# A change to a kernel

A Trainium2 kernel in Tile. Each change is traced through the code before it is run; then its result is given, and at the end why.

## The inputs

From the reference program:

~~~python
kernel_name = 'mk_decoder_preln_d1_seqx_r4_682b52'
~~~

The reference program's inputs, by name, type and shape:

~~~text
x: float32 [8, 512, 256]
ctx_1024: float32 [8, 64, 256]
mask_BxSxS2_if1: int32 [8, 512, 64]
L0_attn_w_qkv: float32 [768, 256]
L0_attn_w_out: float32 [256, 256]
L0_xattn_Wq: float32 [256, 256]
L0_xattn_bq: float32 [256]
L0_xattn_Wk: float32 [256, 256]
L0_xattn_bk: float32 [256]
L0_xattn_Wv: float32 [256, 256]
L0_xattn_bv: float32 [256]
L0_xattn_Wo: float32 [256, 256]
L0_xattn_bo: float32 [256]
L0_ffn_Wqkv: float32 [768, 256]
L0_ffn_bqkv: float32 [768]
L0_ffn_Wo: float32 [256, 256]
L0_ffn_bo: float32 [256]
L0_ffn_g1: float32 [256]
L0_ffn_be1: float32 [256]
L0_ffn_g2: float32 [256]
L0_ffn_be2: float32 [256]
L0_ffn_Wg: float32 [8, 256]
L0_ffn_W1: float32 [8, 256, 1024]
L0_ffn_b1: float32 [8, 1024]
L0_ffn_W2: float32 [8, 1024, 256]
L0_ffn_b2: float32 [8, 256]
~~~

## The kernel

This version passes the check below. Parts that the changes do not touch are left out, as marked.

~~~python
# ... lines 1 to 10 stand in the diff
PSUM = bass.MemoryType.PSUM
B, S, D = 8, 512, 256
P = 128
NC = S // P
H, HD = 16, 16
NKC = 64
PRE = 16
FH, FHD = 4, 64
E, DF = 8, 1024
NFC = DF // P
GP = P // B
NG = 4
NBLK = S // (GP * NG)
EPS = 1e-5
NEG = -1e30
NGRP = S // GP
NT = (B * S + E * (P - 1)) // P
ROW = 2 * D + 1
# ... lines 29 to 43 stand in the diff
    nc.sync.dma_start(cst, a["consts"])
    ident = cst[:, C_ID : C_ID + P]
    blk = cst[:, C_BM : C_BM + P]
    mask_e = cst[:, C_MISC : C_MISC + 1]
    mask_o = cst[:, C_MISC + 1 : C_MISC + 2]
    upto_q = const.tile([P, P], I32, name="upto_q")
    nc.vector.tensor_copy(upto_q, cst[:, C_TRI : C_TRI + P])
    upto_k = cst[:, C_TRI + P : C_TRI + 2 * P]
    nhalf = const.tile([P, NG], F32, name="nhalf")
# ... lines 53 to 58 left out
        t = pool.tile([P, n], F32, name="col_" + name)
        nc.sync.dma_start(t, ap.rearrange("(c p) -> p c", p=P), allow_slow_non_contiguous=True)
        return t
    def weights(pool, name):
        n = a[name].shape[1]
# ... lines 64 to 85 stand in the diff
                nc.vector.tensor_copy(dst[:, hf, :], ps.rearrange("p i t -> p (i t)"))
            else:
                nc.scalar.copy(dst[:, hf, :], ps.rearrange("p i t -> p (i t)"))
    def project(ps, w, o0, xT):
        for k in range(2):
            nc.tensor.matmul(ps, w[:, k, o0 : o0 + P], xT[:, k, :], start=k == 0, stop=k == 1)
    def project_rows(ps, w, o0, xT, t0):
        for k in range(2):
            nc.tensor.matmul(
                ps, xT[:, k, t0 : t0 + P], w[:, k, o0 : o0 + D], start=k == 0, stop=k == 1
# ... lines 96 to 116 stand in the diff
        xwo = weights(wp, "xwo")
        xbk = col(wp, a["xbk"], 2, "xbk")
# ... lines 119 to 135 stand in the diff
                for k in range(2):
                    nc.tensor.matmul(
                        ps[r * 64 : (r + 1) * 64, :D],
                        ctxT[:, k, b * NKC : (b + 1) * NKC],
                        xwv[:, k, :],
# ... lines 141 to 143 left out
            for r in range(2):
                rows = slice(r * 64, (r + 1) * 64)
                nc.vector.tensor_tensor(
                    vc[rows, b, :, r * HD : (r + 1) * HD],
                    ps[rows, :D].rearrange("p (j d) -> p j d", d=2 * HD)[:, :, r * HD : (r + 1) * HD],
                    xbv[rows].rearrange("p (j d) -> p j d", d=2 * HD)[:, :, r * HD : (r + 1) * HD],
                    ALU.add,
                )
        vzs = []
# ... lines 153 to 171 stand in the diff
                ps = ps_m.tile([P, 2, D], F32, tag="m")
                for i in range(2):
                    project_rows(ps[:, i, :], wqkv, 2 * D, xT, (2 * c2 + i) * P)
# ... lines 175 to 184 stand in the diff
                    nc.tensor.matmul(
                        ps[:, hf, :],
                        cst[:PRE, C_REP : C_REP + P],
                        vz[:PRE, 0, r, hf * P : (hf + 1) * P],
                        start=r == 0,
                        stop=r == 1,
                    )
                nc.vector.tensor_tensor(
                    kg[:, hf, :].rearrange("p (j r k) -> p j r k", r=2, k=PRE),
                    kz[:, hf, :, :PRE].unsqueeze(1).to_broadcast([P, 4, 2, PRE]),
                    blk.rearrange("p (j r k) -> p j r k", r=2, k=PRE),
                    ALU.mult,
                )
# ... lines 198 to 228 stand in the diff
            for jj in range(2):
                s4 = s[:, 4 * jj : 4 * jj + 4, :P].rearrange("p (j r) k -> p j r k", r=2)
                if c == 0:
                    nc.vector.tensor_tensor(
                        s4,
                        ps[jj][:, :, :, 0, :],
                        cst[:, C_CUR : C_CUR + P].unsqueeze(1).unsqueeze(1).to_broadcast([P, 2, 2, P]),
                        ALU.add,
                    )
                else:
                    nc.scalar.copy(s4, ps[jj][:, :, :, 0, :])
                    nc.vector.copy_predicated(
                        s4,
                        upto_q.unsqueeze(1).unsqueeze(1).to_broadcast([P, 2, 2, P]),
# ... lines 243 to 256 stand in the diff
                    s[:PRE, :, :PRE],
                    s[:PRE, :, :PRE],
                    cst[:PRE, C_CUR : C_CUR + PRE].unsqueeze(1).to_broadcast([PRE, 8, PRE]),
                    ALU.add,
# ... lines 261 to 266 stand in the diff
                    s[:, h, :nk],
                    s[:, h, :nk],
                    AF.Exp,
# ... lines 270 to 284 stand in the diff
                    nc.vector.tensor_copy(pT[:, hs, :], pt)
                else:
                    nc.scalar.copy(pT[:, hs, :], pt)
                if c:
                    nc.gpsimd.tensor_tensor(
                        pc[:, hs, :],
                        pT[:, hs, :],
# ... lines 292 to 423 stand in the diff
    fbqkv = col(wp, a["fbqkv"][: 2 * D], 4, "fbqkv")
    fbv = wp.tile([P, D], F32, name="fbv")
    nc.sync.dma_start(fbv, a["fbqkv"][2 * D :].partition_broadcast(P))
    fbo = row_bcast(wp, "fbo")
    g1, be1, g2, be2 = (row_bcast(wp, n) for n in ("g1", "be1", "g2", "be2"))
    wg = weights(wp, "wg")
    w2 = wp.tile([P, E, NFC, D], F32, name="w2")
    for e in range(E):
        nc.gpsimd.dma_start(w2[:, e], a["W2"][e].rearrange("(c p) d -> p c d", p=P))
    fx = ctx.enter_context(tc.tile_pool(name="fx", bufs=2))
    fs = ctx.enter_context(tc.tile_pool(name="fs", bufs=2))
    fh = ctx.enter_context(tc.tile_pool(name="fh", bufs=10))
    ws = ctx.enter_context(tc.tile_pool(name="ws", bufs=3))
    mo = ctx.enter_context(tc.tile_pool(name="mo", bufs=2))
    tb = []
    for i in range(3):
        tb.append(wp.tile([P, ROW], F32, name=f"tb{i}"))
        nc.gpsimd.memset(tb[i], 0.0)
    ones = wp.tile([P, P], F32, name="ones")
    nc.gpsimd.memset(ones, 1.0)
    seen = wp.tile([P, E], F32, name="seen0")
    nc.gpsimd.memset(seen, 0.0)
    def over_tiles(row):
        return row.unsqueeze(1).to_broadcast([P, NG, D])
    for n in range(NBLK):
        x2 = fx.tile([P, NG, D], F32, tag="x2", name=f"x2_{n}")
        for g in range(NG):
            p0 = (n * NG + g) * GP
            nc.sync.dma_start(x2[:, g, :], x2d[:, p0 : p0 + GP, :])
        yr = fx.tile([P, NG, ROW], F32, tag="y", name=f"y_{n}")
# ... lines 454 to 460 stand in the diff
            ps = ps_f.tile([P, 512], F32, tag="a")
            project(ps, fwqkv, hf * P, xT)
            t = fh.tile([P, 512], F32, tag="h")
            nc.vector.tensor_scalar(t, ps, fbqkv[:, hf : hf + 1], 0.125, ALU.add, ALU.mult)
            qT.append(t)
            ps = ps_f.tile([P, 512], F32, tag="a")
            project(ps, fwqkv, D + hf * P, xT)
            t = fh.tile([P, 512], F32, tag="h")
            nc.scalar.activation(t, ps, AF.Identity, bias=fbqkv[:, 2 + hf : 3 + hf])
            kT.append(t)
        vs = []
        for gg in range(NG // 2):
            ps = ps_m.tile([P, 2, D], F32, tag="m")
            for i in range(2):
                project_rows(ps[:, i, :], fwqkv, 2 * D, xT, (2 * gg + i) * P)
            t = fh.tile([P, 2, D], F32, tag="h")
            nc.vector.tensor_tensor(t, ps, fbv.unsqueeze(1).to_broadcast([P, 2, D]), ALU.add)
            vs.append(t)
        for g in range(NG):
            t0 = g * P
            s = fs.tile([P, FH, P], F32, tag="s")
            s4 = s.rearrange("p (f r) t -> p f r t", r=2)
            for r in range(2):
                rows = slice(64 * r, 64 * r + 64)
                ps = ps_f.tile([P, 2, P], F32, tag="a")
                for hf in range(2):
                    nc.tensor.matmul(
                        ps[:, hf, :],
                        qT[hf][rows, t0 : t0 + P],
                        kT[hf][rows, t0 : t0 + P],
# ... lines 491 to 493 left out
                nc.vector.tensor_tensor(
                    s4[:, :, r, :],
                    ps,
                    cst[:, C_FM : C_FM + P].unsqueeze(1).to_broadcast([P, 2, P]),
                    ALU.add,
                )
            nm = small.tile([P, FH], F32, tag="fnm")
            nc.vector.tensor_reduce(nm, s, AX.X, ALU.max, negate=True)
            sm = small.tile([P, FH], F32, tag="fsm")
            for h in range(FH):
                nc.scalar.activation(
                    s[:, h, :], s[:, h, :], AF.Exp, bias=nm[:, h : h + 1], accum_out=sm[:, h : h + 1]
# ... lines 506 to 512 stand in the diff
            nc.scalar.copy(pT, pt)
            av = ps_m.tile([P, 2, P], F32, tag="m")
            for h in range(FH):
                hf, r = divmod(h, 2)
                nc.tensor.matmul(
                    av[64 * r : 64 * r + 64, hf, :],
                    vs[g // 2][:, g % 2, h * FHD : (h + 1) * FHD],
                    pT[:, h, :],
# ... lines 521 to 523 left out
            oT = fs.tile([P, 2, P], F32, tag="oT")
            nc.vector.tensor_copy(oT, av)
            ps = ps_m.tile([P, D], F32, tag="m")
            project_rows(ps, fwo, 0, oT, 0)
            nc.vector.tensor_tensor(y[:, g, :], ps, y[:, g, :], ALU.add)
        layernorm(y, y)
        nc.gpsimd.tensor_tensor(y, y, over_tiles(g1), ALU.mult)
        nc.gpsimd.tensor_tensor(y, y, over_tiles(be1), ALU.add)
        nc.gpsimd.tensor_tensor(yr[:, :, D : 2 * D], x2, over_tiles(be2), ALU.add)
        nc.vector.tensor_copy(
# ... lines 534 to 540 stand in the diff
                nc.tensor.matmul(
                    ps[:, g, :], yT[:, k, g * P : (g + 1) * P], wg[:, k, :], start=k == 0, stop=k == 1
                )
        lg = small.tile([P, NG, E], F32, tag="lg")
        nc.vector.tensor_copy(lg, ps)
        top = small.tile([P, NG], F32, tag="top")
        mk = small.tile([P, NG, E], F32, tag="emk")
        for i in range(2):
            nc.vector.tensor_reduce(top, lg, AX.X, ALU.max)
            nc.vector.tensor_tensor(
                mk, lg, top.unsqueeze(2).to_broadcast([P, NG, E]), ALU.is_equal
            )
# ... lines 553 to 559 stand in the diff
            )
            nc.tensor.matmul(pr[:, g, :], ones, seen, start=False, stop=True)
            nseen = small.tile([P, E], F32, tag="seen", name=f"seen{n}_{g}")
            nc.vector.tensor_tensor(nseen, seen, mk[:, g, :], ALU.add)
            seen = nseen
        rk = small.tile([P, NG, E], F32, tag="rk")
        nc.vector.tensor_tensor(
            rk, pr, cst[:, C_E4 : C_E4 + E].unsqueeze(1).to_broadcast([P, NG, E]), ALU.add
        )
        nc.vector.tensor_tensor(rk, rk, mk, ALU.mult)
        slot = small.tile([P, NG], F32, tag="slot")
        nc.vector.tensor_reduce(slot, rk, AX.X, ALU.add)
        sloti = small.tile([P, NG], I32, tag="sloti")
        nc.vector.tensor_copy(sloti, slot)
        for g in range(NG):
            nc.gpsimd.indirect_dma_start(
                out=rows_d,
                out_offset=bass.IndirectOffsetOnAxis(ap=sloti[:, g : g + 1], axis=0),
# ... lines 578 to 584 stand in the diff
    def by_pairs(n, m, name):
        return wp.tile([P, n, m], F32, name=name)
    t8 = by_pairs(E, NGRP, "t8")
    nc.vector.tensor_tensor(
        t8,
        cnt.unsqueeze(2).to_broadcast([P, E, NGRP]),
        cst[:, C_128 : C_128 + NGRP].unsqueeze(1).to_broadcast([P, E, NGRP]),
        ALU.is_gt,
    )
    nt = wp.tile([P, E], F32, name="nt")
    nc.vector.tensor_reduce(nt, t8, AX.X, ALU.add)
    sc = by_pairs(E, E, "sc")
    nc.vector.tensor_tensor(
        sc,
        nt.unsqueeze(1).to_broadcast([P, E, E]),
        cst[:, C_SCAN : C_SCAN + E * E].rearrange("p (a b) -> p a b", b=E),
        ALU.mult,
    )
    first = wp.tile([P, E], F32, name="first")
    nc.vector.tensor_reduce(first, sc, AX.X, ALU.add)
    last = wp.tile([P, E], F32, name="last")
    nc.vector.tensor_tensor(last, first, nt, ALU.add)
    tiles = cst[:, C_TILE : C_TILE + NT].unsqueeze(2).to_broadcast([P, NT, E])
    own = by_pairs(NT, E, "own")
    nc.vector.tensor_tensor(own, tiles, first.unsqueeze(1).to_broadcast([P, NT, E]), ALU.is_ge)
# ... lines 610 to 630 left out
    nc.vector.tensor_tensor(tmp8, own, off.unsqueeze(1).to_broadcast([P, NT, E]), ALU.mult)
    src = wp.tile([P, NT], F32, name="src")
    nc.vector.tensor_reduce(src, tmp8, AX.X, ALU.add)
    nc.vector.tensor_tensor(src, src, pos, ALU.add)
    nc.vector.tensor_tensor(src, src, void, ALU.add)
    srci = wp.tile([P, NT], I32, name="srci")
    nc.vector.tensor_copy(srci, src)
    for i in range(NT):
# ... lines 639 to 645 left out
        nc.sync.dma_start(
            b2, a["b2"][bass.ds(e_sp, 1)].to_broadcast([P, D])
        )
        t = tb[i % len(tb)]
        nc.gpsimd.indirect_dma_start(
            out=t.bitcast(I32),
            out_offset=None,
            in_=rows_d,
            in_offset=bass.IndirectOffsetOnAxis(ap=srci[:, i : i + 1], axis=0),
            bounds_check=E * B * S - 1,
            oob_is_err=False,
# ... lines 657 to 663 stand in the diff
        nc.vector.tensor_copy(tT, pt)
        h = mo.tile([P, NFC, P], F32, tag="h")
        for f4 in range(2):
            ps = ps_f.tile([P, 4, P], F32, tag="a")
# ... lines 668 to 673 left out
            for j in range(4):
# ... lines 675 to 677 left out
                else:
                    nc.vector.tensor_scalar(h[:, f, :], ps[:, j, :], b1[:, f : f + 1], 0.0, ALU.add, ALU.max)
        ps = ps_m.tile([P, D], F32, tag="m")
# ... lines 681 to 685 left out
        nc.gpsimd.tensor_tensor(r, t[:, :D], b2, ALU.add)
        nc.vector.tensor_tensor(r, ps, r, ALU.add)
# ... lines 688 to 697 left out
        nc.gpsimd.indirect_dma_start(
# ... lines 699 to 702 left out
            bounds_check=B * S - 1,
            oob_is_err=False,
        )
def _constants():
    import numpy as np
    i = np.arange(P)
    c = np.zeros((P, C_N), np.float32)
    c[:, C_ID : C_ID + P] = np.eye(P)
    far = np.float32(NEG)
    cur = np.where(i[None, :] <= i[:, None], 0, far)
# ... lines 713 to 716 left out
    c[:, C_BM : C_BM + P] = i[:, None] // HD == i[None, :] // HD
    c[:, C_FM : C_FM + P] = np.where(i[:, None] % GP == i[None, :] % GP, 0, far)
    c[:PRE, C_REP : C_REP + P] = i[:PRE, None] == i[None, :] % PRE
    c[:, C_REV : C_REV + E] = np.arange(E, 0, -1)
    c[:, C_LT : C_LT + P] = i[:, None] < i[None, :]
    c[:, C_TOK : C_TOK + NGRP] = (i // GP * S + i % GP)[:, None] + GP * np.arange(NGRP)
    c[:, C_POS : C_POS + NT] = i[:, None] + P * np.arange(NT)
    c[:, C_TILE : C_TILE + NT] = np.arange(NT)
# ... lines 725 to 730 stand in the diff
def build(nc, arrays):
    args = {
        name: nc.dram_tensor(f"in_{name}", v.shape, mybir.dt.from_np(v.dtype), kind="ExternalInput").ap()
        for name, v in arrays.items()
    }
    out = nc.dram_tensor("out_0", (B, S, D), F32, kind="ExternalOutput").ap()
    with tile.TileContext(nc) as tc:
        decoder_kernel(tc, args, out)
def layout(i):
    import numpy as np
    def t(name):
        return np.ascontiguousarray(np.asarray(i[name]).T)
    def v(name):
        return np.ascontiguousarray(np.asarray(i[name]))
    return {
# ... lines 746 to 751 stand in the diff
        "xwq": t("L0_xattn_Wq"),
        "xbq": v("L0_xattn_bq"),
        "xwk": t("L0_xattn_Wk"),
        "xbk": v("L0_xattn_bk"),
        "xwv": t("L0_xattn_Wv"),
        "xbv": v("L0_xattn_bv"),
        "xwo": t("L0_xattn_Wo"),
# ... lines 759 to 769 left out
        "b1": np.ascontiguousarray(v("L0_ffn_b1").reshape(E, NFC, P).transpose(0, 2, 1)),
# ... lines 771 to 773 left out
def kernel(**inputs):
    import concourse.bacc as bacc
    from concourse.bass_utils import run_bass_kernel_spmd
# ... lines 777 to 781 left out
~~~

## The check

Each version is built for the chip and then run in the instruction-level simulator with its race detector on. The run must end, and the outputs must be finite and agree with the reference within bounds. A version can fail by a data race, a semaphore race, a deadlock, NaN or inf, wrong values, a read of memory that it has not written, or a refusal by the build. The simulator fills memory that was never written with NaN and refuses most reads of bytes that still belong to an earlier tile. Tile gives a tile its slot at its first write; tiles of one tag take their slots in the order in which the code first writes them, while other ready work may be reordered; a deadlock over slots is found when the kernel is built.

## Change 1, to the kernel above

~~~diff
--- before.py
+++ after.py
@@ -1,10 +1,11 @@
-from contextlib import ExitStack
+from contextlib import ExitStack, contextmanager
 import concourse.bass as bass
 import concourse.tile as tile
 from concourse import mybir
 from concourse._compat import with_exitstack
 F32 = mybir.dt.float32
 I32 = mybir.dt.int32
+BF16 = mybir.dt.bfloat16
 AF = mybir.ActivationFunctionType
 ALU = mybir.AluOpType
 AX = mybir.AxisListType
@@ -29,15 +30,42 @@
 FAR = 1 << 20
 C_ID, C_CUR, C_TRI, C_BM, C_FM, C_REP, C_REV, C_MISC = (0, 128, 256, 512, 768, 896, 1024, 1032)
 C_LT, C_TOK, C_POS, C_TILE, C_128, C_SCAN, C_E4 = (1036, 1164, 1196, 1236, 1276, 1308, 1372)
-C_N = 1380
+C_H32, C_OF32, C_SELX, C_QUAD = (1380, 1636, 1892, 2148)
+C_N = 2152
+@contextmanager
+def in_order(tc):
+    traced = tc.nc.cur_bb.bb.instructions
+    before = len(traced)
+    yield
+    et = mybir.EngineType
+    last = {et.PE: None, et.DVE: None, et.Activation: None, et.Pool: None}
+    for i in list(traced)[before:]:
+        if i.engine in last:
+            if last[i.engine] is not None:
+                tc.add_manual_dep(
+                    i,
+                    last[i.engine].name,
+                    mybir.DependencyInfo(mybir.DependencyClass.NoSync, mybir.DependencyReason.DATA),
+                    reason="in_order",
+                )
+            last[i.engine] = i
+def in_steps(works):
+    step = 0
+    works = sorted(works, key=lambda w: w[0])
+    active = []
+    while works or active:
+        while works and works[0][0] <= step:
+            active.insert(0, works.pop(0)[1])
+        for w in list(active):
+            if next(w, StopIteration) is StopIteration:
+                active.remove(w)
+        step += 1
 @with_exitstack
 def decoder_kernel(ctx: ExitStack, tc: tile.TileContext, a: dict, out: bass.AP):
     nc = tc.nc
     dram = ctx.enter_context(tc.tile_pool(name="dram", bufs=1, space=bass.MemoryType.DRAM))
     const = ctx.enter_context(tc.tile_pool(name="const", bufs=1))
     small = ctx.enter_context(tc.tile_pool(name="small", bufs=4))
-    ps_t = ctx.enter_context(tc.tile_pool(name="ps_t", bufs=2, space=PSUM))
-    ps_m = ctx.enter_context(tc.tile_pool(name="ps_m", bufs=2, space=PSUM))
     x2d = dram.tile([B, S, D], F32, name="x2d")
     rows_d = dram.tile([E * B * S, ROW], I32, name="rows_d")
     cst = const.tile([P, C_N], F32, name="cst")
@@ -64,22 +92,23 @@
         t = pool.tile([P, 2, n], F32, name="w_" + name)
         nc.sync.dma_start(t, a[name].rearrange("(k p) o -> p k o", p=P))
         return t
-    def layernorm(dst, src):
+    def layernorm(dst, src, engine=nc.vector):
         st = small.tile([P, NG, 6], F32, tag="st")
         mv = small.tile([P, NG, 2], F32, tag="mv")
         rs = small.tile([P, NG], F32, tag="rs")
         for i in range(NG):
             nc.vector.bn_stats(st[:, i, :], src[:, i, :])
+        for i in range(NG):
             nc.vector.bn_aggr(mv[:, i, :], st[:, i, :])
         nc.vector.tensor_scalar(rs, mv[:, :, 1], EPS, None, ALU.add)
         nc.gpsimd.tensor_tensor(rs, rs, nhalf, ALU.pow)
         for i in range(NG):
-            nc.vector.tensor_scalar(
+            engine.tensor_scalar(
                 dst[:, i, :], src[:, i, :], mv[:, i, 0:1], rs[:, i : i + 1], ALU.subtract, ALU.mult
             )
-    def transposed(dst, src):
+    def transposed(dst, src, pool):
         for hf in range(2):
-            ps = ps_t.tile([P, NG, P], F32, tag="tr")
+            ps = pool.tile([P, NG, P], F32, tag="m")
             for i in range(NG):
                 nc.tensor.transpose(ps[:, i, :], src[:, i, hf * P : (hf + 1) * P], ident)
             if hf == 0:
@@ -96,21 +125,15 @@
             )
     with ExitStack() as p1:
         ps_a = p1.enter_context(tc.tile_pool(name="ps_a", bufs=2, space=PSUM))
+        ps_m = p1.enter_context(tc.tile_pool(name="ps_m", bufs=4, space=PSUM))
         wp = p1.enter_context(tc.tile_pool(name="wp1", bufs=1))
         act = p1.enter_context(tc.tile_pool(name="act", bufs=2))
-        xact = p1.enter_context(tc.tile_pool(name="xact", bufs=1))
-        sp = p1.enter_context(tc.tile_pool(name="sp", bufs=3))
-        ptp = p1.enter_context(tc.tile_pool(name="ptp", bufs=3))
+        one = p1.enter_context(tc.tile_pool(name="one", bufs=1))
+        sp = p1.enter_context(tc.tile_pool(name="sp", bufs=4))
+        ptp = p1.enter_context(tc.tile_pool(name="ptp", bufs=2))
         tmp = p1.enter_context(tc.tile_pool(name="tmp", bufs=4))
-        def load_x(b):
-            xb = act.tile([P, NC, D], F32, tag="xb", name=f"xb{b}")
-            nc.sync.dma_start(xb, a["x"][b].rearrange("(c p) d -> p c d", p=P))
-            return xb
-        x_next = load_x(0)
         wqkv = weights(wp, "wqkv")
         wout = weights(wp, "wout")
-        ctxT = wp.tile([P, 2, B * NKC], F32, name="ctxT")
-        nc.sync.dma_start(ctxT, a["ctxT"].rearrange("(k p) t -> p k t", p=P))
         xwk = weights(wp, "xwk")
         xwv = weights(wp, "xwv")
         xwq = weights(wp, "xwq")
@@ -119,17 +142,39 @@
         xbq = col(wp, a["xbq"], 2, "xbq")
         xbv = row_bcast(wp, "xbv")
         xbo = row_bcast(wp, "xbo")
-        def project2(w, o0, xT):
-            ps = ps_a.tile([P, 2, 512], F32, tag="a")
-            for hf in range(2):
-                project(ps[:, hf, :], w, o0 + hf * P, xT)
-            return ps
-        kc = wp.tile([P, 2, B * NKC], F32, name="kc")
-        ps = project2(xwk, 0, ctxT)
-        for hf in range(2):
-            nc.vector.tensor_scalar(kc[:, hf, :], ps[:, hf, :], xbk[:, hf : hf + 1], None, ALU.add)
+        ident_b = wp.tile([P, P], BF16, name="ident_b")
+        nc.vector.tensor_copy(ident_b, ident)
+        twice_b = wp.tile([NKC, 2, NKC], BF16, name="twice_b")
+        nc.vector.tensor_copy(
+            twice_b, cst[:NKC, C_ID : C_ID + NKC].unsqueeze(1).to_broadcast([NKC, 2, NKC])
+        )
+        selx_b = wp.tile([P, 2, P], BF16, name="selx_b")
+        nc.vector.tensor_copy(
+            selx_b, cst[:, C_SELX : C_SELX + 2 * P].rearrange("p (f k) -> p f k", f=2)
+        )
+        nxs = []
+        for i in range(2):
+            nxs.append(wp.tile([P, 2, 4, 32], BF16, name=f"nx{i}"))
+            nc.gpsimd.memset(nxs[i], 0.0)
+        heads32 = cst[:, C_H32 : C_H32 + 8 * 32].rearrange("p (j h) -> p j h", j=8)
+        of32 = cst[:, C_OF32 : C_OF32 + 2 * P].rearrange("p (f d) -> p f d", f=2)
+        kc = wp.tile([P, 2, B, 2, NKC], F32, name="kc")
         vc = wp.tile([P, B, H // 2, 2 * HD], F32, name="vc")
         nc.gpsimd.memset(vc, 0.0)
+        ctxT = one.tile([P, 2, B * NKC], F32, tag="xT", name="ctxT")
+        nc.sync.dma_start(ctxT, a["ctxT"].rearrange("(k p) t -> p k t", p=P))
+        for hf in range(2):
+            ps = ps_m.tile([P, 512], F32, tag="m")
+            project(ps, xwk, hf * P, ctxT)
+            for r, mask in enumerate((mask_e, mask_o)):
+                nc.vector.tensor_scalar(
+                    kc[:, hf, :, r, :],
+                    ps.rearrange("p (b k) -> p b k", k=NKC),
+                    xbk[:, hf : hf + 1],
+                    mask,
+                    ALU.add,
+                    ALU.mult,
+                )
         for b in range(B):
             ps = ps_m.tile([P, 512], F32, tag="m")
             for r in range(2):
@@ -153,19 +198,33 @@
         for i in range(2):
             vzs.append(wp.tile([P, NC, 2, D], F32, name=f"vz{i}"))
             nc.gpsimd.memset(vzs[i], 0.0)
-        def self_attention(b, xb):
-            xn = act.tile([P, NC, D], F32, tag="xn", name=f"xn{b}")
-            layernorm(xn, xb)
-            xT = act.tile([P, 2, S], F32, tag="xT", name=f"xT{b}")
-            transposed(xT, xn)
-            qT = act.tile([P, 2, S], F32, tag="qT", name=f"qT{b}")
-            nc.scalar.activation(qT, project2(wqkv, 0, xT), AF.Copy, scale=0.25)
-            kz = act.tile([P, 2, 2, S], F32, tag="kz", name=f"kz{b}")
-            ps = project2(wqkv, D, xT)
-            nc.vector.tensor_scalar(kz[:, :, 0, :], ps, mask_e, None, ALU.mult)
-            nc.scalar.activation(kz[:, :, 1, :], ps, AF.Copy, scale=mask_o)
-            vz = vzs[b % 2]
-            dz = act.tile([P, NC - 1, 2, D], F32, tag="dz", name=f"dz{b}")
+        rows = [slice(32 * j, 32 * j + 32) for j in range(4)]
+        state = [{} for _ in range(B)]
+        def self_projections(b):
+            t = state[b]
+            t["x"] = xb = act.tile([P, NC, D], F32, tag="xb", bufs=3, name=f"xb{b}")
+            nc.sync.dma_start(xb, a["x"][b].rearrange("(c p) d -> p c d", p=P))
+            yield
+            xn = one.tile([P, NC, D], F32, tag="xn", name=f"xn{b}")
+            layernorm(xn, xb, nc.gpsimd)
+            yield
+            xT = one.tile([P, 2, S], F32, tag="xT", name=f"xT{b}")
+            transposed(xT, xn, ps_m)
+            yield
+            t["q"] = qT = act.tile([P, 2, S], F32, tag="qT", name=f"qT{b}")
+            for hf in range(2):
+                ps = ps_m.tile([P, 512], F32, tag="m")
+                project(ps, wqkv, hf * P, xT)
+                nc.scalar.activation(qT[:, hf, :], ps, AF.Copy, scale=0.25)
+            yield
+            t["k"] = kz = act.tile([P, 2, 2, S], F32, tag="kz", name=f"kz{b}")
+            for hf in range(2):
+                ps = ps_m.tile([P, 512], F32, tag="m")
+                project(ps, wqkv, D + hf * P, xT)
+                nc.vector.tensor_scalar(kz[:, hf, 0, :], ps, mask_e, None, ALU.mult)
+                nc.scalar.activation(kz[:, hf, 1, :], ps, AF.Copy, scale=mask_o)
+            yield
+            t["v"] = vz = vzs[b % 2]
             def of_heads(t, r):
                 return t.rearrange("p c (j r d) -> p c j r d", r=2, d=HD)[:, :, :, r, :]
             for c2 in range(NC // 2):
@@ -175,10 +234,12 @@
                 vc2 = vz[:, 2 * c2 : 2 * c2 + 2]
                 nc.vector.tensor_copy(of_heads(vc2[:, :, 0, :], 0), of_heads(ps, 0))
                 nc.scalar.copy(of_heads(vc2[:, :, 1, :], 1), of_heads(ps, 1))
+            yield
+            t["dv"] = dz = act.tile([P, NC - 1, 2, D], F32, tag="dz", name=f"dz{b}")
             for c in range(1, NC):
                 nc.gpsimd.tensor_tensor(dz[:, c - 1], vz[:, c], vz[:, c - 1], ALU.subtract)
-            kg = act.tile([P, 2, P], F32, tag="kg", name=f"kg{b}")
-            vg = act.tile([P, 2, P], F32, tag="vg", name=f"vg{b}")
+            t["kg"] = kg = act.tile([P, 2, P], F32, tag="kg", name=f"kg{b}")
+            t["vg"] = vg = act.tile([P, 2, P], F32, tag="vg", name=f"vg{b}")
             ps = ps_m.tile([P, 2, P], F32, tag="m")
             for hf in range(2):
                 for r in range(2):
@@ -198,31 +259,43 @@
             nc.vector.tensor_tensor(
                 vg, ps, blk.unsqueeze(1).to_broadcast([P, 2, P]), ALU.mult
             )
-            oT = act.tile([P, 2, S], F32, tag="oT", name=f"oT{b}")
-            for c in range(NC):
-                for hf in range(2):
-                    self_heads(b, c, hf, qT, kz, vz, dz, kg, vg, oT)
+            t["o"] = act.tile([P, 2, S], F32, tag="oT", name=f"oT{b}")
+        def add_output(b, w, oT):
+            xb = state[b]["x"]
             for c2 in range(NC // 2):
                 ps = ps_m.tile([P, 2, D], F32, tag="m")
                 for i in range(2):
-                    project_rows(ps[:, i, :], wout, 0, oT, (2 * c2 + i) * P)
+                    project_rows(ps[:, i, :], w, 0, oT, (2 * c2 + i) * P)
                 sl = xb[:, 2 * c2 : 2 * c2 + 2, :]
                 nc.vector.tensor_tensor(sl, ps, sl, ALU.add)
-        def self_heads(b, c, hf, qT, kz, vz, dz, kg, vg, oT):
+        def self_output(b):
+            add_output(b, wout, state[b]["o"])
+            yield
+        def self_heads(b, c, hf):
+            t = state[b]
+            qT, kz, vz, dz, kg, vg, oT = (t[k] for k in ("q", "k", "v", "dv", "kg", "vg", "o"))
             q0 = c * P
             nk = P if c == 0 else P + PRE
             s = sp.tile([P, 8, P + PRE], F32, tag="s")
-            rows = [slice(32 * j, 32 * j + 32) for j in range(4)]
             nw = 1 if c == 0 else 2
             ps = []
             for jj in range(2):
-                t = ps_a.tile([P, 2, 512], F32, tag="a", name=f"sc{jj}")
-                ps.append(t[:, :, : 2 * nw * P].rearrange("p j (r w k) -> p j r w k", r=2, w=nw))
+                tl = ps_a.tile([P, 2, 512], F32, tag="a", name=f"sc{jj}")
+                ps.append(tl[:, :, : 2 * nw * P].rearrange("p j (r w k) -> p j r w k", r=2, w=nw))
             for j in range(4):
                 nc.tensor.matmul(
                     ps[j // 2][:, j % 2].rearrange("p r w k -> p r (w k)"),
                     qT[rows[j], hf, q0 : q0 + P],
                     kz[rows[j], hf, :, q0 + P - nw * P : q0 + P],
+                    start=True,
+                    stop=True,
+                )
+            if c > 0:
+                pq = ps_m.tile([P, 8, PRE], F32, tag="m", name="pq")
+                nc.tensor.matmul(
+                    pq.rearrange("p h k -> p (h k)"),
+                    qT[:, hf, q0 : q0 + P],
+                    kg[:, hf, :],
                     start=True,
                     stop=True,
                 )
@@ -243,14 +316,6 @@
                         ps[jj][:, :, :, 1, :],
                     )
             if c > 0:
-                pq = ps_m.tile([P, 8, PRE], F32, tag="m", name="pq")
-                nc.tensor.matmul(
-                    pq.rearrange("p h k -> p (h k)"),
-                    qT[:, hf, q0 : q0 + P],
-                    kg[:, hf, :],
-                    start=True,
-                    stop=True,
-                )
                 nc.scalar.copy(s[:, :, P:], pq)
             if c == 1:
                 nc.gpsimd.tensor_tensor(
@@ -261,6 +326,7 @@
                 )
             nm = tmp.tile([P, 8], F32, tag="nm")
             nc.vector.tensor_reduce(nm, s[:, :, :nk], AX.X, ALU.max, negate=True)
+            yield
             sm = tmp.tile([P, 8], F32, tag="sm")
             for h in range(8):
                 nc.scalar.activation(
@@ -270,15 +336,17 @@
                     bias=nm[:, h : h + 1],
                     accum_out=sm[:, h : h + 1],
                 )
+            yield
+            if c:
+                sg = tmp.tile([P, 8, PRE], F32, tag="sg")
+                nc.gpsimd.tensor_copy(sg, s[:, :, P:])
             rc = tmp.tile([P, 8], F32, tag="rc")
             nc.vector.reciprocal(rc, sm)
-            rx = tmp.tile([P, 8, HD], F32, tag="rx")
-            nc.gpsimd.tensor_copy(rx, rc.unsqueeze(2).to_broadcast([P, 8, HD]))
             pT = ptp.tile([P, 8, P], F32, tag="pT")
             pc = ptp.tile([P, 8, P], F32, tag="pc", name="pc") if c else pT
             for jj in range(2):
                 hs = slice(4 * jj, 4 * jj + 4)
-                pt = ps_t.tile([P, 4, P], F32, tag="tr")
+                pt = ps_m.tile([P, 4, P], F32, tag="m", name="pt")
                 for h in range(4):
                     nc.tensor.transpose(pt[:, h, :], s[:, 4 * jj + h, :P], ident)
                 if jj == 0:
@@ -292,132 +360,203 @@
                         upto_k.unsqueeze(1).to_broadcast([P, 4, P]),
                         ALU.mult,
                     )
-            av = ps_m.tile([P, P], F32, tag="m", name="av")
+            rx = tmp.tile([P, 8, HD], F32, tag="rx")
+            nc.gpsimd.tensor_copy(rx, rc.unsqueeze(2).to_broadcast([P, 8, HD]))
             if c:
-                pg = ps_t.tile([P, P], F32, tag="tr")
-                sg = tmp.tile([P, 8, PRE], F32, tag="sg")
-                nc.gpsimd.tensor_copy(sg, s[:, :, P:])
+                pg = ps_m.tile([P, P], F32, tag="m", name="pg")
                 nc.tensor.transpose(pg, sg.rearrange("p h k -> p (h k)"), ident)
                 pgT = tmp.tile([P, P], F32, tag="pgT")
                 nc.vector.tensor_copy(pgT, pg)
+            yield
+            ar = ps_m.tile([P, 2, P], F32, tag="m", name="ar")
+            av = ar[:, 0, :]
+            if c:
                 nc.tensor.matmul(av, vg[:, hf, :], pgT, start=True, stop=False, skip_group_check=True)
             terms = [(vz[:, c], pT)] if c == 0 else [(vz[:, c - 1], pT), (dz[:, c - 1], pc)]
-            for t, (v, p) in enumerate(terms):
+            for i, (v, p) in enumerate(terms):
                 for r in range(2):
                     for j in range(4):
                         cols = hf * P + 32 * j
                         nc.tensor.matmul(
-                            av[32 * j : 32 * j + 32, :],
+                            av[rows[j], :],
                             v[:, r, cols : cols + 32],
                             p[:, 2 * j + r, :],
                             start=c == 0 and r == 0,
-                            stop=t == len(terms) - 1 and r == 1,
+                            stop=i == len(terms) - 1 and r == 1,
                             skip_group_check=True,
                         )
-            rT = ps_t.tile([P, P], F32, tag="tr")
-            nc.tensor.matmul(rT, rx.rearrange("p h d -> p (h d)"), ident, start=True, stop=True)
-            rTs = tmp.tile([P, P], F32, tag="rTs")
-            nc.scalar.copy(rTs, rT)
-            nc.vector.tensor_tensor(oT[:, hf, q0 : q0 + P], av, rTs, ALU.mult)
-        def context_attention(b, xb):
-            xn = act.tile([P, NC, D], F32, tag="xn", name=f"yn{b}")
-            layernorm(xn, xb)
-            xT = act.tile([P, 2, S], F32, tag="xT", name=f"yT{b}")
-            transposed(xT, xn)
+            nc.tensor.matmul(
+                ar[:, 1, :], rx.rearrange("p h d -> p (h d)"), ident, start=True, stop=True,
+                skip_group_check=True,
+            )
+            rT = tmp.tile([P, P], F32, tag="rT")
+            nc.scalar.copy(rT, ar[:, 1, :])
+            yield
+            nc.vector.tensor_tensor(oT[:, hf, q0 : q0 + P], av, rT, ALU.mult)
+        def context_start(b):
+            t = state[b]
+            xb = t["x"]
+            mi = one.tile([P, NC, NKC], I32, tag="mi", name=f"mi{b}")
+            nc.sync.dma_start(mi, a["mask"][b].rearrange("(c p) k -> p c k", p=P))
+            t["mq"] = mq = one.tile([P, NC, NKC], BF16, tag="mq", name=f"mq{b}")
+            nc.gpsimd.tensor_scalar(mq, mi, 0.0, NEG, ALU.is_equal, ALU.mult)
+            mj = one.tile([NKC, S], I32, tag="mj", name=f"mj{b}")
+            nc.sync.dma_start(mj, a["maskT"][b])
+            t["mk"] = mk = one.tile([NKC, S], BF16, tag="mk", name=f"mk{b}")
+            nc.gpsimd.tensor_scalar(mk, mj, 0.0, NEG, ALU.is_equal, ALU.mult)
+            xn = one.tile([P, NC, D], F32, tag="xn", name=f"yn{b}")
+            layernorm(xn, xb, nc.gpsimd)
             nc.gpsimd.tensor_tensor(xb, xb, xbo.unsqueeze(1).to_broadcast([P, NC, D]), ALU.add)
-            qe = xact.tile([P, 2, S], F32, tag="qe", name=f"xqe{b}")
-            qo = xact.tile([P, 2, S], F32, tag="qo", name=f"xqo{b}")
-            qT = xact.tile([P, 2, S], F32, tag="xqT", name=f"xqT{b}")
-            ps = project2(xwq, 0, xT)
+            yield
+            xT = one.tile([P, 2, S], F32, tag="xT", name=f"yT{b}")
+            transposed(xT, xn, ps_m)
+            yield
+            t["xq"] = qT = one.tile([P, 2, S], F32, tag="xqT", name=f"xqT{b}")
             for hf in range(2):
+                ps = ps_m.tile([P, 512], F32, tag="m")
+                project(ps, xwq, hf * P, xT)
                 nc.vector.tensor_scalar(
-                    qT[:, hf, :], ps[:, hf, :], xbq[:, hf : hf + 1], 0.25, ALU.add, ALU.mult
-                )
-                nc.gpsimd.tensor_scalar(qe[:, hf, :], qT[:, hf, :], mask_e, None, ALU.mult)
-                nc.gpsimd.tensor_scalar(qo[:, hf, :], qT[:, hf, :], mask_o, None, ALU.mult)
-            mi = xact.tile([P, NC, NKC], I32, tag="mi", name=f"mi{b}")
-            nc.sync.dma_start(mi, a["mask"][b].rearrange("(c p) k -> p c k", p=P))
-            mk = xact.tile([P, NC, NKC], F32, tag="mk", name=f"mk{b}")
-            nc.vector.tensor_scalar(mk, mi, 0.0, None, ALU.not_equal)
-            mb = xact.tile([P, NC, NKC], F32, tag="mb", name=f"mb{b}")
-            nc.vector.tensor_scalar(mb, mk, -1.0, 1e9, ALU.add, ALU.mult)
-            oT = act.tile([P, 2, S], F32, tag="oT", name=f"xoT{b}")
-            for c in range(NC):
-                q0 = c * P
-                s = sp.tile([P, H, NKC], F32, tag="xs", bufs=2)
-                s5 = s.rearrange("p (f j r) k -> p f j r k", f=2, j=4)
-                for jj in range(2):
-                    ps2 = ps_a.tile([P, 2, 512], F32, tag="a")
-                    for j in (2 * jj, 2 * jj + 1):
-                        rows = slice(32 * j, 32 * j + 32)
-                        ps = ps2[:, j % 2, : 4 * NKC].rearrange("p (f r k) -> p f r k", f=2, r=2)
-                        for hf in range(2):
-                            for r, q in enumerate((qe, qo)):
-                                nc.tensor.matmul(
-                                    ps[:, hf, r, :],
-                                    q[rows, hf, q0 : q0 + P],
-                                    kc[rows, hf, b * NKC : (b + 1) * NKC],
-                                    start=True,
-                                    stop=True,
-                                )
-                        for hf in range(2):
-                            nc.vector.tensor_tensor(
-                                s5[:, hf, j],
-                                ps[:, hf],
-                                mk[:, c, :].unsqueeze(1).to_broadcast([P, 2, NKC]),
-                                ALU.mult,
-                            )
-                nc.gpsimd.tensor_tensor(
-                    s, s, mb[:, c, :].unsqueeze(1).to_broadcast([P, H, NKC]), ALU.add
-                )
-                mx = tmp.tile([P, H], F32, tag="mx")
-                nc.vector.tensor_reduce(mx, s, AX.X, ALU.max)
-                nc.gpsimd.tensor_tensor(
-                    s, s, mx.unsqueeze(2).to_broadcast([P, H, NKC]), ALU.subtract
-                )
-                nc.scalar.activation(s, s, AF.Exp)
-                sm = tmp.tile([P, H], F32, tag="xsm")
-                nc.vector.tensor_reduce(sm, s, AX.X, ALU.add)
-                nc.vector.reciprocal(sm, sm)
-                nc.gpsimd.tensor_tensor(
-                    s, s, sm.unsqueeze(2).to_broadcast([P, H, NKC]), ALU.mult
-                )
-                av = ps_m.tile([P, 2, P], F32, tag="m")
+                    qT[:, hf, :], ps, xbq[:, hf : hf + 1], 0.25, ALU.add, ALU.mult
+                )
+            t["mT"] = one.tile([P, S], BF16, tag="mT", name=f"mT{b}")
+            t["xp"] = {}
+        def context_maxima(b, cc):
+            t = state[b]
+            qT = t["xq"]
+            ps = [ps_a.tile([P, 2, 2, 4, NKC], F32, tag="a", name=f"xq{jj}") for jj in range(2)]
+            for i in range(2):
                 for hf in range(2):
-                    pt = ps_t.tile([P, 4, P], F32, tag="tr")
-                    for j in range(4):
-                        h = hf * 8 + 2 * j
-                        nc.tensor.transpose(
-                            pt[:, j, :], s[:, h : h + 2, :].rearrange("p r k -> p (r k)"), ident
-                        )
-                    pT = ptp.tile([P, 4, P], F32, tag="xpT")
-                    if hf == 0:
-                        nc.vector.tensor_copy(pT, pt)
-                    else:
-                        nc.scalar.copy(pT, pt)
                     for j in range(4):
                         nc.tensor.matmul(
-                            av[32 * j : 32 * j + 32, hf, :],
-                            vc[:, b, hf * 4 + j, :],
-                            pT[:, j, :],
-                            start=True,
-                            stop=True,
+                            ps[j // 2][:, j % 2, i, 2 * hf : 2 * hf + 2, :],
+                            qT[rows[j], hf, (2 * cc + i) * P : (2 * cc + i + 1) * P],
+                            kc[rows[j], hf, b],
+                            start=i == hf == 0,
+                            stop=False,
+                            skip_group_check=True,
                         )
-                nc.scalar.copy(oT[:, :, q0 : q0 + P], av)
-            for c2 in range(NC // 2):
-                ps = ps_m.tile([P, 2, D], F32, tag="m")
+            for j in range(4):
                 for i in range(2):
-                    project_rows(ps[:, i, :], xwo, 0, oT, (2 * c2 + i) * P)
-                sl = xb[:, 2 * c2 : 2 * c2 + 2, :]
-                nc.vector.tensor_tensor(sl, ps, sl, ALU.add)
+                    nc.tensor.matmul(
+                        ps[j // 2][:, j % 2, i],
+                        ident_b,
+                        t["mq"][:, 2 * cc + i, :].unsqueeze(1).to_broadcast([P, 4, NKC]),
+                        start=False,
+                        stop=i == 1,
+                        skip_group_check=True,
+                    )
+            nm = tmp.tile([P, 4, 2, 4], F32, tag="xnm")
+            for jj in range(2):
+                nc.vector.tensor_reduce(
+                    nm[:, 2 * jj : 2 * jj + 2], ps[jj], AX.X, ALU.max, negate=True
+                )
+            nx = nxs[cc]
+            nmv = nm.rearrange("p j i x -> p i j x")
+            nc.vector.tensor_copy(nx[:, :, :, 0:8:2], nmv)
+            nc.vector.tensor_tensor(nx[:, :, :, 1:8:2], nmv, nx[:, :, :, 0:8:2], ALU.subtract)
+            yield
+            pm = ps_m.tile([P, 2, P], BF16, tag="m", name="pm")
+            for i in range(2):
+                nc.tensor.transpose(pm[:, i, :], nx[:, i].rearrange("p j x -> p (j x)"), ident_b)
+            nc.scalar.copy(
+                t["mT"][:, 2 * cc * P : 2 * (cc + 1) * P], pm.rearrange("p i q -> p (i q)")
+            )
+        def context_scores(b, hf):
+            t = state[b]
+            qT = t["xq"]
+            ps = [ps_a.tile([P, 2, S], F32, tag="a", name=f"xk{jj}") for jj in range(2)]
+            for j in range(4):
+                nc.tensor.matmul(
+                    ps[j // 2][:, j % 2],
+                    kc[rows[j], hf, b].rearrange("p r k -> p (r k)"),
+                    qT[rows[j], hf, :],
+                    start=True,
+                    stop=False,
+                )
+            for j in range(4):
+                nc.tensor.matmul(
+                    ps[j // 2][:, j % 2],
+                    twice_b.rearrange("p r k -> p (r k)"),
+                    t["mk"],
+                    start=False,
+                    stop=False,
+                )
+            for j in range(4):
+                nc.tensor.matmul(
+                    ps[j // 2][:, j % 2],
+                    selx_b[rows[j], hf, :],
+                    t["mT"][rows[j], :],
+                    start=False,
+                    stop=True,
+                )
+            for jj in range(2):
+                p = ptp.tile([P, 2, S], F32, tag="xp", bufs=4, name="xp")
+                nc.scalar.activation(p, ps[jj], AF.Exp)
+                t["xp"][hf, jj] = p
+            yield
+        def context_end(b):
+            t = state[b]
+            oT = one.tile([P, 2, S], F32, tag="xoT", name=f"xoT{b}")
+            den = ps_m.tile([P, P], F32, tag="m", name="den")
+            for hf in range(2):
+                av = ps_m.tile([P, S], F32, tag="m", name="xav")
+                for j in range(4):
+                    nc.tensor.matmul(
+                        av[rows[j], :],
+                        vc[:, b, 4 * hf + j, :],
+                        t["xp"][hf, j // 2][:, j % 2, :],
+                        start=True,
+                        stop=True,
+                        skip_group_check=True,
+                    )
+                nc.scalar.copy(oT[:, hf, :], av)
+            for hf in range(2):
+                for j in range(4):
+                    for c in range(NC):
+                        nc.tensor.matmul(
+                            den[rows[c], :],
+                            heads32[:, 4 * hf + j, :],
+                            t["xp"][hf, j // 2][:, j % 2, c * P : (c + 1) * P],
+                            start=hf == j == 0,
+                            stop=hf == 1 and j == 3,
+                            skip_group_check=True,
+                        )
+            rd = tmp.tile([P, P], F32, tag="rd", bufs=1)
+            nc.vector.reciprocal(rd, den)
+            rz = one.tile([P, NC, P], F32, tag="rz", name=f"rz{b}")
+            nc.gpsimd.tensor_tensor(
+                rz,
+                rd.unsqueeze(1).to_broadcast([P, NC, P]),
+                cst[:, C_QUAD : C_QUAD + NC].unsqueeze(2).to_broadcast([P, NC, P]),
+                ALU.mult,
+            )
+            yield
+            for hf in range(2):
+                ps = ps_m.tile([P, S], F32, tag="m")
+                nc.tensor.matmul(
+                    ps, of32[:, hf, :], rz.rearrange("p c q -> p (c q)"), start=True, stop=True
+                )
+                nc.vector.tensor_tensor(oT[:, hf, :], ps, oT[:, hf, :], ALU.mult)
+            yield
+            add_output(b, xwo, oT)
+            nc.sync.dma_start(x2d[b].rearrange("(c p) d -> p c d", p=P), t["x"])
+        works = []
         for b in range(B):
-            xb = x_next
-            if b + 1 < B:
-                x_next = load_x(b + 1)
-            self_attention(b, xb)
-            context_attention(b, xb)
-            nc.sync.dma_start(x2d[b].rearrange("(c p) d -> p c d", p=P), xb)
+            s0 = 12 * b + 8
+            works.append((s0 - 8, self_projections(b)))
+            for u, at in enumerate((0, 1, 2, 3, 4, 5, 6, 9)):
+                works.append((s0 + at, self_heads(b, u // 2, u % 2)))
+            works.append((s0 + 14, self_output(b)))
+            works.append((s0 + 15, context_start(b)))
+            works.append((s0 + 19, context_maxima(b, 0)))
+            works.append((s0 + 20, context_maxima(b, 1)))
+            works.append((s0 + 22, context_scores(b, 0)))
+            works.append((s0 + 23, context_scores(b, 1)))
+            works.append((s0 + 24, context_end(b)))
+        with in_order(tc):
+            in_steps(works)
     ps_f = ctx.enter_context(tc.tile_pool(name="ps_f", bufs=4, space=PSUM))
+    ps_m = ctx.enter_context(tc.tile_pool(name="ps_m2", bufs=4, space=PSUM))
     wp = ctx.enter_context(tc.tile_pool(name="wp2", bufs=1))
     fwqkv = weights(wp, "fwqkv")
     fwo = weights(wp, "fwo")
@@ -454,7 +593,7 @@
         y = yr[:, :, :D]
         layernorm(y, x2)
         xT = fx.tile([P, 2, 512], F32, tag="xT", name=f"fxT_{n}")
-        transposed(xT, y)
+        transposed(xT, y, ps_m)
         nc.gpsimd.tensor_tensor(y, y, over_tiles(fbo), ALU.add)
         qT, kT = [], []
         for hf in range(2):
@@ -506,7 +645,7 @@
                 )
             nc.vector.reciprocal(sm, sm)
             nc.gpsimd.tensor_tensor(s, s, sm.unsqueeze(2).to_broadcast([P, FH, P]), ALU.mult)
-            pt = ps_t.tile([P, FH, P], F32, tag="tr")
+            pt = ps_m.tile([P, FH, P], F32, tag="m")
             for h in range(FH):
                 nc.tensor.transpose(pt[:, h, :], s[:, h, :], ident)
             pT = fs.tile([P, FH, P], F32, tag="pT")
@@ -534,7 +673,7 @@
             yr[:, :, 2 * D], cst[:, C_TOK + n * NG : C_TOK + (n + 1) * NG]
         )
         yT = fx.tile([P, 2, 512], F32, tag="xT", name=f"fyT_{n}")
-        transposed(yT, y)
+        transposed(yT, y, ps_m)
         ps = ps_m.tile([P, NG, E], F32, tag="m")
         for g in range(NG):
             for k in range(2):
@@ -553,7 +692,7 @@
             if i == 0:
                 rev = cst[:, C_REV : C_REV + E].unsqueeze(1).to_broadcast([P, NG, E])
                 nc.vector.tensor_tensor(lg, mk, rev, ALU.mult)
-        pr = ps_t.tile([P, NG, E], F32, tag="tr")
+        pr = ps_m.tile([P, NG, E], F32, tag="m")
         for g in range(NG):
             nc.tensor.matmul(
                 pr[:, g, :], cst[:, C_LT : C_LT + P], mk[:, g, :], start=True, stop=False
@@ -578,7 +717,7 @@
                 in_=yr[:, g, :].bitcast(I32),
                 in_offset=None,
             )
-    pn = ps_t.tile([P, E], F32, tag="tr")
+    pn = ps_m.tile([P, E], F32, tag="m")
     nc.tensor.matmul(pn, ones, seen, start=True, stop=True)
     cnt = wp.tile([P, E], F32, name="cnt")
     nc.vector.tensor_copy(cnt, pn)
@@ -657,7 +796,7 @@
         )
         to = small.tile([P, 1], I32, tag="to")
         nc.vector.tensor_tensor(to, t[:, 2 * D : 2 * D + 1], void[:, i : i + 1], ALU.add)
-        pt = ps_t.tile([P, 2, P], F32, tag="tr")
+        pt = ps_m.tile([P, 2, P], F32, tag="m")
         for k in range(2):
             nc.tensor.transpose(pt[:, k, :], t[:, k * P : (k + 1) * P], ident)
         tT = mo.tile([P, 2, P], F32, tag="tT")
@@ -725,6 +864,16 @@
     c[:, C_128 : C_128 + NGRP] = P * np.arange(NGRP)
     c[:, C_SCAN : C_SCAN + E * E] = (np.arange(E)[None, :] < np.arange(E)[:, None]).reshape(-1)
     c[:, C_E4 : C_E4 + E] = B * S * np.arange(E)
+    h32 = np.arange(32) % H
+    for j in range(H // 2):
+        c[:, C_H32 + 32 * j : C_H32 + 32 * (j + 1)] = h32[None, :] == 2 * j + i[:, None] // NKC
+    for hf in range(2):
+        c[:, C_OF32 + hf * P : C_OF32 + (hf + 1) * P] = i[:, None] % 32 == hf * 8 + i[None, :] // HD
+    for hf in range(2):
+        c[:, C_SELX + hf * P : C_SELX + (hf + 1) * P] = (
+            i[:, None] % 32 // 2 == 2 * hf + i[None, :] // NKC
+        )
+    c[:, C_QUAD : C_QUAD + NC] = i[:, None] // 32 == np.arange(NC)
     c[:, C_MISC] = i // HD % 2 == 0
     c[:, C_MISC + 1] = i // HD % 2 == 1
     return c
@@ -746,6 +895,7 @@
         "consts": _constants(),
         "x": v("x"),
         "mask": v("mask_BxSxS2_if1"),
+        "maskT": np.ascontiguousarray(v("mask_BxSxS2_if1").transpose(0, 2, 1)),
         "ctxT": np.ascontiguousarray(v("ctx_1024").reshape(B * NKC, D).T),
         "wqkv": t("L0_attn_w_qkv"),
         "wout": t("L0_attn_w_out"),
~~~

### Trace

1. Hunks in order.
- Head: `contextmanager`, `BF16`, constants C_H32 to C_QUAD, `C_N` 2152, `in_order`, `in_steps`; pools `ps_t` and outer `ps_m` go.
- `layernorm` gets an engine; `transposed` a pool and tag "m".
- Phase 1 pools: `ps_a` 2, `ps_m` 4, new `one` with one slot, `sp` 4, `ptp` 2.
- Setup: `ident_b`, `twice_b`, `selx_b`, `nxs`, `heads32`, `of32`; `kc` becomes [P,2,B,2,NKC], masked by parity.
- Self attention becomes generators; `ar` joins `av` and `rT` in one bank.
- Context attention is rewritten with transposed scores; phase 2 uses `ps_m2`; constants and `maskT` are added.

2. PSUM. An `ps_a` tile is 2*512*4 = 4096 bytes, two banks; two slots take 4 banks. `ps_m` takes 4 more, total 8. After `p1` closes, `ps_f` 4 and `ps_m2` 4 make 8. It fits.

3. Phase 1 SBUF in bytes.
- wp1: 6144+2048+8192+64+2048+256+256+512+1024+8192+8192+16384 = 53312.
- act: 12288+8192+16384+12288+4096+8192 = 61440.
- one: 4096+4096+1024+512+2048+1024+4096+1024+4096+2048 = 24064.
- sp 18432; ptp 16384+16384 = 32768; tmp 4*2272+512 = 9600.
- Constants 8608+512+32 = 9152; `small` about 3 KiB.

That is near 202000 against about 212992, more than 5 KiB clear. Phase 2 grows only by 772 floats, 3088 bytes, in `cst`. `w2` is 65536 there, but several tiles stand in left-out lines, so the total cannot be formed. It stays a risk.

4. Does `in_order` with one or few slots deadlock? It chains PE, DVE, ACT and Pool in traced order, so it is enough that every tile's predecessor is finished with earlier in the trace. Work b starts at step 12b. Projections run at 12b+0..6; heads from 12b+8; the last unit ends at 12b+21; `self_output` 12b+22; `context_start` 12b+23..25; maxima 27..29; scores 30, 31; `context_end` 32..34.
- `xb`, 3 slots: last use 12b+34, reuse at 12b+36.
- `xn`, 1 slot: `xn` at 1,2 mod 12, `yn` at 23,24, next `xn` at 25,26. Disjoint.
- `xT`: yT(b) at 24,25; xT(b+2) at 26..29; yT(b+1) at 36. Disjoint; `ctxT` is consumed in setup.
- `mq` 23..28, next 35; `mk` 23..31; `xqT` 25..31, next 37; `mT` 28..31; `xoT` 32..34, next 44.
- `qT`, `kz`, `dz`, `oT`, 2 slots: reuse 24 steps on, after the last head.

All close.

5. Short-lived tags. `in_steps` inserts new work in front, so at a middle step unit t does segment 0, t-1 segment 1, t-2 segment 2, t-3 segment 3, t-4 segment 4. `s` lives three steps with 4 slots. `pT(t-2)` is written while `pT(t-3)` is live: 2 of 2, and `pT(t-4)` was read one step earlier. `xp` takes four of four at 30, 31 and is read at 32. `ps_a` tiles never cross a yield.

6. Tag "m" in `ps_m`: only `ar` crosses a yield, read by `oT[...], av, rT, ALU.mult` a step later. From `self_heads` alone, in between come `pq`, two `pt`, `pg` and the next `ar`, five tiles against 4 slots. Under a strict ring `pg` would wait for `ar`, whose reader stands later on DVE than the `pgT` copy. The slot allocator takes from a free pool, however: `ar` holds one slot, the next `ar` another, and each of the others is read before the next is written in the trace. At most three need be held at once. `den` gets a slot only at its first write, after both `xav` are copied. No cycle.

7. `ar` holds two groups in one bank. The `rT` matmul has `start=True` after all `av` matmuls. The Trainium skill's PSUM page says this clears bits, not data, and nothing accumulates into `av` afterwards. For c == 0 each quadrant gets its own start at r == 0; for c > 0 the `vg` matmul starts the full bank. It closes.

8. `context_maxima`: bank j takes rows[j] matmuls; `start=i == hf == 0` clears once, and the other three column ranges then overwrite because their bits are clear. `ident_b` with `mq` adds 0 or NEG, using all rows. Columns are i, x = 2*hf+r, key. The reduction gives `nm[p,j,i,x]`; `nx` holds high and low bf16 parts at 2x and 2x+1, the other columns zero from the memset. The transpose has bf16 input, identity and output, unit step and even length. Row 32j+2x(+1) of `mT` then holds minus the maximum. `selx` picks `i % 32 // 2 == 2*hf + col//64`: matches.

9. Rounding: the shift is the same for every key of one head and query, so its bf16 error cancels against `den`. Fully masked rows: score plus -1e30 is absorbed, the shift is its exact negative (already a bf16 value), exp is 1 everywhere, uniform as with the old -1e9. Partly masked keys give exp 0. No NaN.

10. `context_scores` puts rows[j] (K=32), `twice_b` (partitions 0..63) and `selx_b[rows[j]]` into one bank. For j = 2 and 3 the row tiles differ: 64..95 or 96..127 against 0..63. Can they overlap in time? The PSUM page of the Trainium skill calls writes of different row tiles of one tiling mode into one bank × quadrant a collision, and only queue order holds here. Between them on PE stand other 512-column matmuls: `tw0` and `tw1` share row groups 0..1 with `tw2`, so `tw2` starts well after kc2; before selx2 comes selx0, whose row group waits on `tw3`. For j = 3 selx3 also stands behind selx0, which follows `tw3` on row group 0. Matmuls start and complete in program order, so the accumulations land in order. The modes also differ (32 and 64 rows). Not fully closed, but nothing shows it failing.

11. `context_end`: `vc[:, b, 4*hf+j]` has partitions (r,k), as has `xp`. `den[rows[c]]` row h sums head 2*(4*hf+j)+r through `heads32`; all 32 rows are nonzero. `rz` keeps quadrant c; `of32` picks row head of it. Shapes 128 by 512 agree. C_QUAD at 2148 plus 4 equals C_N.

12. Operands: GpSimd touches only SBUF (`mi`, `mj`, `xn`, `sg`, `rx`, `rz`, `nx`). Bf16 outputs of elementwise ops go to SBUF. VectorE ops take at most one PSUM input. `rows` is rebound in phase 2 only after the generators finish.

13. The riskiest new access is the row-tile mix of step 10, closed by in-order matmuls with other matmuls between; then the phase 2 space and the slot of `ar`, closed by the free pool. No certain fault was found; the forecast is a pass.

Verdict before the run: it passes the check (chance of passing: 77 in 100).

### Result

The version passed the check.

## Why change 1 passed

A near version failed with a data race:

~~~text
PsumBankConflict: PSUM bank conflict (core 0): PE WRITE(ps_1772) and the earlier PE WRITE(ps_1772) both use PSUM bank 5, partitions 0-31, and nothing orders them: the earlier instruction is PE instruction #769 and engine PE is only synchronized with PE instructions through #746. PSUM collision: two Tensor Engine matmuls from different row tiles (stationary operands at SBUF partitions 0 and 32, tiling mode 32x128) write the same PSUM bank quadrant (partitions 0-127 and 0-127) without ordering. The PE array runs different row tiles of one tiling mode concurrently; on trn2 this is NRT error 1004 (PSUM_COLLISION) at 4 or more fp32 columns per matmul and silently wrong sums at 1-2 columns.
[cut]
~~~

From that version to this one:

~~~diff
--- before.py
+++ after.py
@@ -31,6 +31,6 @@
 C_ID, C_CUR, C_TRI, C_BM, C_FM, C_REP, C_REV, C_MISC = (0, 128, 256, 512, 768, 896, 1024, 1032)
 C_LT, C_TOK, C_POS, C_TILE, C_128, C_SCAN, C_E4 = (1036, 1164, 1196, 1236, 1276, 1308, 1372)
-C_H32, C_OF32, C_SELX = (1380, 1636, 1892)
-C_N = 2148
+C_H32, C_OF32, C_SELX, C_QUAD = (1380, 1636, 1892, 2148)
+C_N = 2152
 @contextmanager
 def in_order(tc):
@@ -522,18 +522,19 @@
                             skip_group_check=True,
                         )
-            rd = tmp.tile([P, P], F32, tag="rd", bufs=2)
+            rd = tmp.tile([P, P], F32, tag="rd", bufs=1)
             nc.vector.reciprocal(rd, den)
+            rz = one.tile([P, NC, P], F32, tag="rz", name=f"rz{b}")
+            nc.gpsimd.tensor_tensor(
+                rz,
+                rd.unsqueeze(1).to_broadcast([P, NC, P]),
+                cst[:, C_QUAD : C_QUAD + NC].unsqueeze(2).to_broadcast([P, NC, P]),
+                ALU.mult,
+            )
             yield
             for hf in range(2):
                 ps = ps_m.tile([P, S], F32, tag="m")
-                for c in range(NC):
-                    nc.tensor.matmul(
-                        ps[:, c * P : (c + 1) * P],
-                        of32[rows[c], hf, :],
-                        rd[rows[c], :],
-                        start=True,
-                        stop=True,
-                        skip_group_check=True,
-                    )
+                nc.tensor.matmul(
+                    ps, of32[:, hf, :], rz.rearrange("p c q -> p (c q)"), start=True, stop=True
+                )
                 nc.vector.tensor_tensor(oT[:, hf, :], ps, oT[:, hf, :], ALU.mult)
             yield
@@ -873,4 +874,5 @@
             i[:, None] % 32 // 2 == 2 * hf + i[None, :] // NKC
         )
+    c[:, C_QUAD : C_QUAD + NC] = i[:, None] // 32 == np.arange(NC)
     c[:, C_MISC] = i // HD % 2 == 0
     c[:, C_MISC + 1] = i // HD % 2 == 1
~~~

The place most open to breaking is the step in `context_end` that spreads `rd` back over the heads. The near version looped over `c` with `of32[rows[c], hf, :]` and `rd[rows[c], :]`, writing `ps[:, c * P : (c + 1) * P]`. Each `c` put K=32 operands on a different row tile, and all four outputs lay in one 2 KiB bank on partitions 0-127.

The message reports this kind of pair: stationary operands at SBUF partitions 0 and 32, mode 32x128, one bank. It prints only `ps_1772`, so the pair is likely `c` = 0 and 1.

The deciding rule stands in the message and on the Trainium skill's PSUM page: TensorE writes from different row tiles of one tiling mode may not meet in a bank quadrant, and queue order alone is not enough. Disjoint columns do not help.

The passing version masks `rd` by `C_QUAD` into `rz`, zero outside quadrant `c`, and issues one full-height matmul per `hf`: `ps, of32[:, hf, :], rz.rearrange("p c q -> p (c q)")`. The zero rows drop out, so the sum is the same.

The remaining K=32 row-sliced matmuls keep one bank per row tile: `ps[j // 2][:, j % 2]` with `rows[j]`. `twice_b` and `ident_b` join those banks in other tiling modes.

On a chip. No chip run of this version is shown, and a pass in the simulator leaves that open.

The trace in hindsight. The forecast was right, but step 11 checked only the shapes and mask of `rz`, not the row-tile conflict it removes.

Step 3 is false: "near 202000" and "more than 5 KiB clear". Its own items sum to 208768 before `small`; with the 3456 of `small` that is 212224 of about 212,800, about 600 bytes left.

Step 13 is false in "closed by in-order matmuls with other matmuls between": program order does not keep row tiles apart. What closes step 10 is that 32-row writers of bank `j` share `rows[j]`, while `twice_b` is in another mode.

The result settles the phase 2 space and step 6's slot doubt for this build. Phase 2's total rested on left-out lines.

To carry over. When K=32 slices at different start partitions feed matmuls, check that different row tiles of one tiling mode never write the same PSUM bank and quadrant without ordering, even in disjoint columns of one output tile. Masking the moving operand and using one full-height matmul removes the conflict.
